# Key layer-norm variance computed in column form and spread by matmul in the setup, with a reordering of two vector steps in the main loop

A Trainium2 kernel in raw Bass, reviewed for correctness before it was run.

## The reference

~~~python
import numpy as np
import jax
import jax.numpy as jnp
def _softmax(x, axis=-1):
    return jax.nn.softmax(x, axis=axis)
def _gelu(x):
    return jax.nn.gelu(x, approximate=True)
def _silu(x):
    return jax.nn.silu(x)
def _sigmoid(x):
    return jax.nn.sigmoid(x)
def _layernorm(x, axis=-1, eps=1e-05):
    m = jnp.mean(x, axis=axis, keepdims=True)
    v = jnp.var(x, axis=axis, keepdims=True)
    return (x - m) / jnp.sqrt(v + eps)
def _scatter_add(tgt, idx, src, axis=0):
    return tgt.at[idx].add(src)
def _segment_sum(src, seg, n):
    return jax.ops.segment_sum(src, seg, n)
kernel_name = 'mk_xattn_seq_d1_seqx_r2_b31990'
def setup_inputs(seed: int=0):
    np.random.seed(seed)
    _w = jnp.asarray
    def _rec_inputs():
        import jax
        import jax.numpy as jnp
        _rk = jax.random.key(seed)
        x = -0.0003929 + 0.9999 * jax.random.normal(jax.random.fold_in(_rk, 1), (4, 2048, 512), jnp.float32)
        _lenS = 2048 - jax.random.randint(jax.random.fold_in(_rk, 7), (4,), 0, max(1, 2048 // 4) + 1, jnp.int32)
        _lenS2 = 77 - jax.random.randint(jax.random.fold_in(_rk, 8), (4,), 0, max(1, 77 // 4) + 1, jnp.int32)
        _ctx_768P = jax.random.normal(jax.random.fold_in(_rk, 11), (4, 16, 384), jnp.float32)
        _ctx_768c = jax.random.dirichlet(jax.random.fold_in(_rk, 511), 0.3 * jnp.ones((16,), jnp.float32), (4, 77))
        _ctx_768t = jnp.einsum('bsk,bkd->bsd', _ctx_768c, _ctx_768P)
        _ctx_768t = _ctx_768t * jax.lax.rsqrt(jnp.mean(jnp.square(_ctx_768t)) + 1e-12) * 0.953939
        ctx_768 = -5.15168e-05 + 0.999825 * (_ctx_768t + 0.3 * jax.random.normal(jax.random.fold_in(_rk, 611), (4, 77, 384), jnp.float32))
        return (x, ctx_768)
    x, ctx_768 = _rec_inputs()
    def _L0_xattn_setup():
        import jax, jax.numpy as jnp
        import numpy as np
        D_TEXT, D_AUDIO, D_HID = (512, 384, 512)
        EPS = 1e-05
        def layer_norm(x, gamma, beta):
            mu = jnp.mean(x, axis=-1, keepdims=True)
            var = jnp.mean(jnp.square(x - mu), axis=-1, keepdims=True)
            return (x - mu) * jax.lax.rsqrt(var + EPS) * gamma + beta
        key = jax.random.key(seed)
        ks = jax.random.split(key, 8)
        B, L, S = (16, 512, 1024)
        def xavier(k, shape):
            bound = np.sqrt(6.0 / (shape[0] + shape[1]))
            return jax.random.uniform(k, shape, jnp.float32, -bound, bound)
        return {'H_l': jax.random.normal(ks[0], (B, L, D_TEXT), jnp.float32), 'H_a': jax.random.normal(ks[1], (B, S, D_AUDIO), jnp.float32), 'W_text': xavier(ks[2], (D_TEXT, D_HID)), 'b_text': jnp.zeros((D_HID,), jnp.float32), 'W_audio': xavier(ks[3], (D_AUDIO, D_HID)), 'b_audio': jnp.zeros((D_HID,), jnp.float32), 'W_out': xavier(ks[4], (D_HID, D_HID)), 'b_out': jnp.zeros((D_HID,), jnp.float32), 'g1': jnp.ones((D_HID,), jnp.float32), 'beta1': jnp.zeros((D_HID,), jnp.float32), 'g2': jnp.ones((D_HID,), jnp.float32), 'beta2': jnp.zeros((D_HID,), jnp.float32), 'g_out': jnp.ones((D_HID,), jnp.float32), 'beta_out': jnp.zeros((D_HID,), jnp.float32)}
    _L0_xattn_all = _L0_xattn_setup()
    _L0_xattn_in = {k: v for k, v in _L0_xattn_all.items() if k in ('W_text', 'b_text', 'W_audio', 'b_audio', 'W_out', 'b_out', 'g1', 'beta1', 'g2', 'beta2', 'g_out', 'beta_out')}
    del _L0_xattn_all
    return {'x': x, 'ctx_768': ctx_768, 'L0_xattn_W_text': _L0_xattn_in['W_text'], 'L0_xattn_b_text': _L0_xattn_in['b_text'], 'L0_xattn_W_audio': _L0_xattn_in['W_audio'], 'L0_xattn_b_audio': _L0_xattn_in['b_audio'], 'L0_xattn_W_out': _L0_xattn_in['W_out'], 'L0_xattn_b_out': _L0_xattn_in['b_out'], 'L0_xattn_g1': _L0_xattn_in['g1'], 'L0_xattn_beta1': _L0_xattn_in['beta1'], 'L0_xattn_g2': _L0_xattn_in['g2'], 'L0_xattn_beta2': _L0_xattn_in['beta2'], 'L0_xattn_g_out': _L0_xattn_in['g_out'], 'L0_xattn_beta_out': _L0_xattn_in['beta_out']}
def reference(x, ctx_768, L0_xattn_W_text, L0_xattn_b_text, L0_xattn_W_audio, L0_xattn_b_audio, L0_xattn_W_out, L0_xattn_b_out, L0_xattn_g1, L0_xattn_beta1, L0_xattn_g2, L0_xattn_beta2, L0_xattn_g_out, L0_xattn_beta_out):
    import jax
    import jax.numpy as jnp
    def _L0_xattn_ref(H_l, H_a, W_text, b_text, W_audio, b_audio, W_out, b_out, g1, beta1, g2, beta2, g_out, beta_out):
        import jax, jax.numpy as jnp
        import numpy as np
        D_TEXT, D_AUDIO, D_HID = (512, 384, 512)
        EPS = 1e-05
        def layer_norm(x, gamma, beta):
            mu = jnp.mean(x, axis=-1, keepdims=True)
            var = jnp.mean(jnp.square(x - mu), axis=-1, keepdims=True)
            return (x - mu) * jax.lax.rsqrt(var + EPS) * gamma + beta
        text_p = jnp.einsum('bld,dh->blh', H_l, W_text) + b_text
        audio_p = jnp.einsum('bsd,dh->bsh', H_a, W_audio) + b_audio
        Q = layer_norm(text_p, g1, beta1)
        K = layer_norm(audio_p, g2, beta2)
        V = audio_p
        scale = 1.0 / np.sqrt(D_HID).astype(np.float32)
        scores = jnp.einsum('blh,bsh->bls', Q, K) * scale
        alpha = jax.nn.softmax(scores, axis=-1)
        H_hyper = jnp.einsum('bls,bsh->blh', alpha, V)
        H_hyper = jnp.einsum('blh,hk->blk', H_hyper, W_out) + b_out
        return layer_norm(H_hyper + H_l, g_out, beta_out)
    x = _L0_xattn_ref(x, ctx_768, L0_xattn_W_text, L0_xattn_b_text, L0_xattn_W_audio, L0_xattn_b_audio, L0_xattn_W_out, L0_xattn_b_out, L0_xattn_g1, L0_xattn_beta1, L0_xattn_g2, L0_xattn_beta2, L0_xattn_g_out, L0_xattn_beta_out)
    return x
_drawn_inputs = setup_inputs
def setup_inputs(seed=0):
    import zlib
    import numpy as np
    out = dict(_drawn_inputs(seed))
    spreads = {'L0_xattn_b_text': (0.0, 0.431),
     'L0_xattn_b_audio': (0.0, 0.1),
     'L0_xattn_b_out': (0.0, 0.1),
     'L0_xattn_g1': (1.0, 0.2),
     'L0_xattn_beta1': (0.0, 0.413),
     'L0_xattn_g2': (1.0, 0.2),
     'L0_xattn_beta2': (0.0, 0.8),
     'L0_xattn_g_out': (1.0, 0.2),
     'L0_xattn_beta_out': (0.0, 0.1)}
    factors = {}
    for name, (base, spread) in spreads.items():
        noise = np.random.default_rng([zlib.crc32(name.encode()), seed]).standard_normal(out[name].shape)
        drawn = base * np.exp(spread * noise) if base else spread * noise
        out[name] = jnp.asarray(drawn.astype(out[name].dtype))
    for name, factor in factors.items():
        out[name] = (out[name] * factor).astype(out[name].dtype)
    return out
~~~

## The kernel before

This version passed the check below.

~~~python
from contextlib import ExitStack
import concourse.bass as bass
from concourse import mybir
F32 = mybir.dt.float32
F32R = mybir.dt.float32r
ALU = mybir.AluOpType
ACT = mybir.ActivationFunctionType
AX_X = mybir.AxisListType.X
P = 128
EPS = 1e-5
def cross_attention(nc, x, ctx, w_text, b_text, w_audio, b_audio, w_out, b_out,
                    g1, beta1, g2, beta2, g_out, beta_out, out):
    B, L, D = x.shape
    _, S, DA = ctx.shape
    H = w_text.shape[1]
    KD, KA, KH = D // P, DA // P, H // P
    SCALE = float(H) ** -0.5
    assert D == H == 4 * P and DA % P == 0 and S < P
    T = 2
    ROWS = T * P
    STEPS = B * L // ROWS
    PER_BATCH = L // ROWS
    BS = B * S
    SW = S + 3
    LIN, NXBAR = S, S + 1
    YW = D - P
    WIDTH = [YW + SW] + [D - k * P + SW for k in range(1, KD)]
    OFFSET = [0, WIDTH[0] + P] + [WIDTH[0] + P + sum(WIDTH[1:k]) for k in range(2, KD)]
    DIAG0 = WIDTH[0]
    COLS = sum(WIDTH) + P
    SCORE_AT = [OFFSET[k] + WIDTH[k] - SW for k in range(KD)]
    with ExitStack() as stack:
        def sb(name, shape, dt=F32):
            return stack.enter_context(nc.sbuf_tensor(name, shape, dt))
        def sem(name):
            return stack.enter_context(nc.semaphore(name))
        psT = stack.enter_context(nc.psum_tensor("psT", [P, T, 512], F32))
        psA = stack.enter_context(nc.psum_tensor("psA", [P, T, 512], F32))
        psB = stack.enter_context(nc.psum_tensor("psB", [P, 512], F32))
        psE = stack.enter_context(nc.psum_tensor("psE", [P, 512], F32))
        psO = stack.enter_context(nc.psum_tensor("psO", [P, T, 512], F32))
        ident = sb("ident", [P, P])
        proj_hi = sb("proj_hi", [P, B, COLS], F32R)
        proj_lo = sb("proj_lo", [P, B, COLS], F32R)
        val_hi = sb("val_hi", [S, B, H], F32R)
        val_lo = sb("val_lo", [S, B, H], F32R)
        score_c = sb("score_c", [P, B, SW])
        score_d = sb("score_d", [P, B, S])
        gain = sb("gain", [P, H])
        shift = sb("shift", [P, H])
        neg_half = sb("neg_half", [P, T])
        eps_sum = sb("eps_sum", [P, T])
        xs = sb("xs", [P, B, T, D])
        x_hi = sb("x_hi", [P, 2, T, D], F32R)
        x_lo = sb("x_lo", [P, 2, T, D], F32R)
        sc = sb("sc", [P, B, T, SW])
        quad_a = sb("quad_a", [P, B, T])
        quad_b = sb("quad_b", [P, B, T])
        var = sb("var", [P, B, T])
        rstd = sb("rstd", [P, B, T])
        logits = sb("logits", [P, 2, T, S])
        neg_max = sb("neg_max", [P, B, T])
        prob = sb("prob", [P, 2, T, S])
        prob_sum = sb("prob_sum", [P, B, T])
        inv_sum = sb("inv_sum", [P, B, T])
        prob_hi = sb("prob_hi", [S, 2, T * P], F32R)
        prob_lo = sb("prob_lo", [S, 2, T * P], F32R)
        hid = sb("hid", [P, 2, T, H])
        sq_sum = sb("sq_sum", [P, B, T])
        var2 = sb("var2", [P, B, T])
        rstd2 = sb("rstd2", [P, B, T])
        shift2 = sb("shift2", [P, B, T])
        zs = sb("zs", [P, B, T, H])
        waste_dve = sb("waste_dve", [P, 4, H], mybir.dt.bfloat16)
        waste_act = sb("waste_act", [P, 2, H], mybir.dt.bfloat16)
        wt = sb("wt", [P, KD, H])
        wa = sb("wa", [P, KA, H])
        wo = sb("wo", [P, KH, H])
        cx = sb("cx", [S, B, DA])
        cxT = sb("cxT", [P, KA, BS])
        wtT = sb("wtT", [P, KH, D])
        wgT = sb("wgT", [P, KH, D])
        vec_rows = sb("vec_rows", [4 * KH, P])
        vec_cols = sb("vec_cols", [P, 4 * KH])
        g1s = sb("g1s", [P, KH])
        bt_rows = sb("bt_rows", [P, H])
        beta1_rows = sb("beta1_rows", [P, H])
        bo_rows = sb("bo_rows", [P, H])
        btT = sb("btT", [P, KH, P])
        beta1T = sb("beta1T", [P, KH, P])
        sums = sb("sums", [P, 16])
        lin = sb("lin", [P, KD])
        vT = sb("vT", [P, KH, BS])
        osums = sb("osums", [P, KH + 1])
        room = [zs[:].rearrange("p b t h -> p (b t h)"), hid[:].rearrange("p c t h -> p (c t h)")]
        used = [0, 0]
        def borrow(where, n):
            used[where] += n
            assert used[where] <= room[where].shape[1]
            return room[where][:, used[where] - n:used[where]]
        vbuf = borrow(0, B * H).rearrange("p (b h) -> p b h", b=B)[0:S]
        kSq = borrow(0, KH * BS).rearrange("p (k n) -> p k n", k=KH)
        neg_half_k = borrow(0, BS)
        kT = borrow(1, KH * BS).rearrange("p (k n) -> p k n", k=KH)
        kvar, krstd = borrow(1, BS), borrow(1, BS)
        mean_of = borrow(1, P)
        wt_loaded, wa_loaded, wo_loaded = sem("wt_loaded"), sem("wa_loaded"), sem("wo_loaded")
        ctx_loaded, vec_loaded = sem("ctx_loaded"), sem("vec_loaded")
        bt_loaded, beta1_loaded, bo_loaded = sem("bt_loaded"), sem("beta1_loaded"), sem("bo_loaded")
        gs_loaded = sem("gs_loaded")
        ident_ready, ones_ready = sem("ident_ready"), sem("ones_ready")
        cxT_psum, cxT_ready = sem("cxT_psum"), sem("cxT_ready")
        vec_psum, vec_ready = sem("vec_psum"), sem("vec_ready")
        g1s_ready = sem("g1s_ready")
        vT_psum, vT_ready = sem("vT_psum"), sem("vT_ready")
        wc_ready, wtT_psum, wtT_ready, wgT_ready = sem("wc_ready"), sem("wtT_psum"), sem("wtT_ready"), sem("wgT_ready")
        bc_ready, rowsT_psum, rowsT_ready = sem("bc_ready"), sem("rowsT_psum"), sem("rowsT_ready")
        g_psum, g_hi, g_lo = sem("g_psum"), sem("g_hi"), sem("g_lo")
        mean_psum, kc_ready, ksq_ready, kvar_psum = sem("mean_psum"), sem("kc_ready"), sem("ksq_ready"), sem("kvar_psum")
        kvar_ready, krstd_ready, kn_ready, kT_ready = sem("kvar_ready"), sem("krstd_ready"), sem("kn_ready"), sem("kT_ready")
        gain_ready = sem("gain_ready")
        osums_ready, wo_ready, bo_ready = sem("osums_ready"), sem("wo_ready"), sem("bo_ready")
        val_psum, val_ready, val_hi_ready, val_lo_ready = sem("val_psum"), sem("val_ready"), sem("val_hi_ready"), sem("val_lo_ready")
        m_psum, m_hi, m_lo, cd_psum, cd_ready = sem("m_psum"), sem("m_hi"), sem("m_lo"), sem("cd_psum"), sem("cd_ready")
        proj_ready0, extras_ready = sem("proj_ready0"), sem("extras_ready")
        dve_own, pool_own, act_own = sem("dve_own"), sem("pool_own"), sem("act_own")
        x_loaded = [[sem(f"x_loaded{b}{t}") for t in range(T)] for b in range(B)]
        out_stored = [sem(f"out_stored{b}") for b in range(B)]
        xT_psum, x_hi_ready, x_lo_ready = sem("xT_psum"), sem("x_hi_ready"), sem("x_lo_ready")
        proj_psum, sc_ready, quad_ready = sem("proj_psum"), sem("sc_ready"), sem("quad_ready")
        var_sum, var_ready, rstd_ready = sem("var_sum"), sem("var_ready"), sem("rstd_ready")
        logits_ready = sem("logits_ready")
        max_ready = sem("max_ready")
        prob_ready = sem("prob_ready")
        inv_ready, probT_psum = sem("inv_ready"), sem("probT_psum")
        prob_hi_ready, prob_lo_ready = sem("prob_hi_ready"), sem("prob_lo_ready")
        mix_psum, hid_ready, sq_ready = sem("mix_psum"), sem("hid_ready"), sem("sq_ready")
        var2_ready, rstd2_ready, shift2_ready = sem("var2_ready"), sem("rstd2_ready"), sem("shift2_ready")
        z_ready, zg_ready, out_ready = sem("z_ready"), sem("zg_ready"), sem("out_ready")
        f32 = lambda ap: ap.bitcast(F32)
        def pipeline(eng, body):
            for b in range(B):
                body(b, 0, lambda lag, b=b: b - lag >= 0)
            with eng.Fori(1, STEPS // B) as i:
                for b in range(B):
                    body(b, i, lambda lag: True)
            for b in range(B):
                body(b, STEPS // B, lambda lag, b=b: b - lag < 0)
        def wait_if_positive(eng, s, per, i, const):
            value = per * B * i + const
            if isinstance(i, int) and value <= 0:
                return
            eng.wait_ge(s, value)
        block = stack.enter_context(nc.Block())
        @block.sync
        def _(sp):
            sp.dma_start(wt[:], w_text.rearrange("(k p) h -> p k h", p=P)).then_inc(wt_loaded, 16)
            sp.dma_start(wa[:], w_audio.rearrange("(k p) h -> p k h", p=P)).then_inc(wa_loaded, 16)
            sp.dma_start(wo[:], w_out.rearrange("(k p) h -> p k h", p=P)).then_inc(wo_loaded, 16)
            for n, row in enumerate((bo_rows,)):
                sp.dma_start(row[:], b_out.rearrange("(a h) -> a h", a=1).to_broadcast([P, H])).then_inc(bo_loaded, 16)
            sp.dma_start(gain[:], g_out.rearrange("(a h) -> a h", a=1).to_broadcast([P, H])).then_inc(gs_loaded, 16)
            sp.dma_start(shift[:], beta_out.rearrange("(a h) -> a h", a=1).to_broadcast([P, H])).then_inc(gs_loaded, 16)
            def body(b, i, live):
                if live(0):
                    for t in range(T):
                        wait_if_positive(sp, hid_ready, T, i, T * (b - B) + t + 1)
                        src = x[b, bass.ds(i * ROWS, ROWS), :].rearrange("(p t) d -> p t d", t=T)[:, t, :]
                        sp.dma_start(xs[:, b, t, :], src).then_inc(x_loaded[b][t], 16)
                if live(5):
                    q, j = (b - 5) % B, i + (b - 5) // B
                    wait_if_positive(sp, out_ready, T, i, T * (b - 5) + T)
                    dst = out[q, bass.ds(j * ROWS, ROWS), :].rearrange("(p t) d -> p t d", t=T)
                    sp.dma_start(dst, zs[:, q, :, :]).then_inc(out_stored[q], 16)
            for b in range(B):
                body(b, 0, lambda lag, b=b: b - lag >= 0)
            for b in range(B):
                body(b, 1, lambda lag, b=b: B + b - lag >= 0)
            with sp.Fori(2, STEPS // B) as i:
                for b in range(B):
                    body(b, i, lambda lag: True)
            for k in range(2):
                for b in range(B):
                    body(b, STEPS // B + k, lambda lag, s=k * B + b: lag > 0 and s - lag < 0)
            for b in range(B):
                sp.wait_ge(out_stored[b], 16 * PER_BATCH)
        @block.gpsimd
        def _(pool):
            nc.gpsimd.memset(ident[:], 1.0).then_inc(pool_own, 1)
            nc.gpsimd.memset(mean_of, 1.0 / H).then_inc(ones_ready, 1)
            nc.gpsimd.memset(neg_half[:], -0.5).then_inc(pool_own, 1)
            nc.gpsimd.memset(eps_sum[:], H * EPS).then_inc(pool_own, 1)
            nc.gpsimd.memset(neg_half_k, -0.5).then_inc(pool_own, 1)
            pool.wait_ge(pool_own, 1)
            nc.gpsimd.affine_select(out=ident[:], in_=ident[:], compare_op=ALU.is_equal, fill=0.0, base=0,
                                    pattern=[[-1, P]], channel_multiplier=1).then_inc(ident_ready, 1)
            nc.gpsimd.memset(score_c[:, :, S:SW], 0.0).then_inc(extras_ready, 1)
            for buf in (proj_hi, proj_lo):
                for k in range(KD):
                    at = SCORE_AT[k]
                    nc.gpsimd.memset(f32(buf[:, :, at + S:at + SW]), 0.0).then_inc(pool_own, 1)
            pool.wait_ge(pool_own, 4 + 2 * KD)
            for k in range(KD):
                at = SCORE_AT[k] + NXBAR
                nc.gpsimd.memset(f32(proj_hi[:, :, at:at + 1]), -1.0 / D).then_inc(extras_ready, 1)
            pool.wait_ge(osums_ready, 1)
            nc.gpsimd.tensor_scalar(bo_rows[:], bo_rows[:], osums[:, KH:KH + 1], 0.0, ALU.add, ALU.add).then_inc(bo_ready, 1)
            pool.wait_ge(pool_own, 4 + 2 * KD)
            for k in range(KH):
                nc.gpsimd.tensor_scalar(wo[:, k, :], wo[:, k, :], osums[:, k:k + 1], 0.0, ALU.add, ALU.add).then_inc(wo_ready, 1)
            pool.wait_ge(kvar_ready, 1)
            nc.gpsimd.tensor_tensor(krstd, kvar, neg_half_k, ALU.pow).then_inc(krstd_ready, 1)
            pool.wait_ge(gs_loaded, 32)
            nc.gpsimd.tensor_scalar(gain[:], gain[:], float(H) ** 0.5, 0.0, ALU.mult, ALU.add).then_inc(gain_ready, 1)
            pool.wait_ge(gain_ready, 1)
            def body(b, i, live):
                if live(2):
                    q = (b - 2) % B
                    wait_if_positive(pool, var_ready, 1, i, b - 1)
                    nc.gpsimd.tensor_tensor(rstd[:, q, :], var[:, q, :], neg_half[:, 0:T], ALU.pow).then_inc(rstd_ready, 1)
                if live(4):
                    q = (b - 4) % B
                    for t in range(T):
                        wait_if_positive(pool, z_ready, T, i, T * (b - 4) + t + 1)
                        nc.gpsimd.tensor_tensor(zs[:, q, t, :], zs[:, q, t, :], gain[:], ALU.mult).then_inc(zg_ready, 1)
                if live(3):
                    q = (b - 3) % B
                    wait_if_positive(pool, sq_ready, T, i, T * (b - 3) + T)
                    nc.gpsimd.tensor_tensor(var2[:, q, :], sq_sum[:, q, :], eps_sum[:], ALU.add).then_inc(var2_ready, 1)
                    wait_if_positive(pool, var2_ready, 1, i, b - 2)
                    nc.gpsimd.tensor_tensor(rstd2[:, q, :], var2[:, q, :], neg_half[:, 0:T], ALU.pow).then_inc(rstd2_ready, 1)
                    wait_if_positive(pool, rstd2_ready, 1, i, b - 2)
                    nc.gpsimd.tensor_tensor(shift2[:, q, :], sc[:, q, :, NXBAR], rstd2[:, q, :], ALU.mult).then_inc(shift2_ready, 1)
                if live(4):
                    q = (b - 4) % B
                    for t in range(T):
                        wait_if_positive(pool, zg_ready, T, i, T * (b - 4) + t + 1)
                        nc.gpsimd.tensor_tensor(zs[:, q, t, :], zs[:, q, t, :], shift[:], ALU.add).then_inc(out_ready, 1)
            pipeline(pool, body)
        @block.scalar
        def _(act):
            act.dma_start(cx[:], ctx.rearrange("b s d -> s b d")).then_inc(ctx_loaded, 16)
            for n, v in enumerate((g1, g2, beta2, b_audio)):
                act.dma_start(vec_rows[n * KH:(n + 1) * KH, :], v.rearrange("(k p) -> k p", p=P)).then_inc(vec_loaded, 16)
            act.dma_start(bt_rows[:], b_text.rearrange("(a h) -> a h", a=1).to_broadcast([P, H])).then_inc(bt_loaded, 16)
            act.dma_start(beta1_rows[:], beta1.rearrange("(a h) -> a h", a=1).to_broadcast([P, H])).then_inc(beta1_loaded, 16)
            for k in range(KA):
                act.wait_ge(cxT_psum, k + 1)
                nc.scalar.activation(cxT[:, k, :], (psA[:, 0], psA[:, 1], psB)[k][:, 0:BS], ACT.Copy).then_inc(cxT_ready, 1)
            act.wait_ge(vec_ready, 1)
            for k in range(KH):
                act.wait_ge(vT_psum, k + 1)
                nc.scalar.activation(vT[:, k, :], (psT[:, 0], psT[:, 1], psO[:, 0], psO[:, 1])[k][:, 0:BS], ACT.Identity,
                                     bias=vec_cols[:, 3 * KH + k:3 * KH + k + 1]).then_inc(vT_ready, 1)
            act.wait_ge(wo_loaded, 16)
            act.wait_ge(bo_loaded, 16)
            for k in range(KH + 1):
                row = wo[:, k, :] if k < KH else bo_rows[:]
                if k >= 2:
                    act.wait_ge(act_own, k - 1)
                last = nc.scalar.activation(waste_act[:, k % 2, :], row, ACT.Copy, scale=-1.0 / H, accum_out=osums[:, k:k + 1])
                last.then_inc(act_own if k < KH else osums_ready, 1)
            act.wait_ge(g1s_ready, 1)
            for k in range(KH):
                act.wait_ge(wtT_ready, k + 1)
                nc.scalar.activation(wgT[:, k, :], wtT[:, k, :], ACT.Copy, scale=g1s[:, k:k + 1]).then_inc(wgT_ready, 1)
            act.wait_ge(rowsT_psum, 1)
            for k in range(KH):
                nc.scalar.activation(btT[:, k, :], psB[:, k * P:(k + 1) * P], ACT.Copy, scale=g1s[:, k:k + 1])
            act.wait_ge(rowsT_psum, 2)
            nc.scalar.activation(beta1T[:], psE[:], ACT.Copy, scale=SCALE).then_inc(rowsT_ready, 1)
            for k in range(KH):
                act.wait_ge(kc_ready, k + 1)
                nc.scalar.activation(kSq[:, k, :], kT[:, k, :], ACT.Square).then_inc(ksq_ready, 1)
            for k in range(KD):
                act.wait_ge(g_psum, k + 1)
                src = (psA[:, 0], psA[:, 1], psO[:, 0], psO[:, 1])[k]
                at = DIAG0 if k == 0 else OFFSET[k]
                last = nc.scalar.activation(proj_hi[:, 0, at:at + P], src[:, 0:P], ACT.Copy, scale=1.0 / H)
                if k < KD - 1:
                    n = D - (k + 1) * P
                    at = 0 if k == 0 else OFFSET[k] + P
                    last = nc.scalar.activation(proj_hi[:, 0, at:at + n], src[:, P:P + n], ACT.Copy, scale=2.0 / H)
                last.then_inc(g_hi, 1)
            for b in range(B):
                act.wait_ge(val_ready, b + 1)
                nc.scalar.activation(val_hi[:, b, :], vbuf[:, b, :], ACT.Copy).then_inc(val_hi_ready, 1)
            for k in range(KH):
                act.wait_ge(kn_ready, k + 1)
                nc.scalar.activation(kT[:, k, :], kT[:, k, :], ACT.Identity,
                                     bias=vec_cols[:, 2 * KH + k:2 * KH + k + 1]).then_inc(kT_ready, 1)
            for k in range(KD):
                act.wait_ge(m_psum, k + 1)
                src = (psA[:, 0], psA[:, 1], psO[:, 0], psO[:, 1])[k]
                nc.scalar.activation(proj_hi[:, :, SCORE_AT[k]:SCORE_AT[k] + S],
                                     src[:, 0:BS].rearrange("p (b s) -> p b s", b=B), ACT.Copy).then_inc(m_hi, 1)
            def hi_part(b, i, t):
                wait_if_positive(act, xT_psum, T, i, T * b + t + 1)
                wait_if_positive(act, proj_psum, T, i, T * (b - 2) + t + 1)
                nc.scalar.activation(x_hi[:, b % 2, t, :], psT[:, t, :], ACT.Copy).then_inc(x_hi_ready, 1)
            def square(b, i, t):
                q = (b - 3) % B
                wait_if_positive(act, hid_ready, T, i, T * (b - 3) + t + 1)
                wait_if_positive(act, sq_ready, T, i, T * (b - 4) + t + 1)
                nc.scalar.activation(waste_act[:, t, :], hid[:, (b - 3) % 2, t, :], ACT.Square,
                                     bias=sc[:, q, t, NXBAR:NXBAR + 1],
                                     accum_out=sq_sum[:, q, t:t + 1]).then_inc(sq_ready, 1)
            def body(b, i, live):
                if live(0):
                    hi_part(b, i, 0)
                if live(3):
                    square(b, i, 0)
                if live(2):
                    q = (b - 2) % B
                    wait_if_positive(act, max_ready, 1, i, b - 1)
                    wait_if_positive(act, probT_psum, 1, i, b - 3)
                    for t in range(T):
                        nc.scalar.activation(prob[:, b % 2, t, :], logits[:, b % 2, t, :], ACT.Exp,
                                             bias=neg_max[:, q, t:t + 1],
                                             accum_out=prob_sum[:, q, t:t + 1]).then_inc(prob_ready, 1)
                if live(3):
                    square(b, i, 1)
                if live(0):
                    hi_part(b, i, 1)
                if live(2):
                    wait_if_positive(act, probT_psum, 1, i, b - 1)
                    wait_if_positive(act, mix_psum, T, i, T * (b - 4) + T)
                    nc.scalar.activation(prob_hi[:, b % 2, :], psE[0:S, 0:T * P], ACT.Copy).then_inc(prob_hi_ready, 1)
                if live(3):
                    q = (b - 3) % B
                    wait_if_positive(act, shift2_ready, 1, i, b - 2)
                    stored = i + (b - 3) // B
                    if not isinstance(stored, int) or stored > 0:
                        act.wait_ge(out_stored[q], 16 * stored)
                    for t in range(T):
                        nc.scalar.activation(zs[:, q, t, :], hid[:, (b - 3) % 2, t, :], ACT.Identity,
                                             bias=shift2[:, q, t:t + 1], scale=rstd2[:, q, t:t + 1]).then_inc(z_ready, 1)
            pipeline(act, body)
        @block.vector
        def _(dve):
            own = [0]
            def link(ins):
                own[0] += 1
                ins.then_inc(dve_own, 1)
                dve.wait_ge(dve_own, own[0])
            dve.wait_ge(wt_loaded, 16)
            link(nc.vector.reduce_sum(sums[:, 0:KD], wt[:], axis=AX_X))
            link(nc.vector.tensor_scalar(sums[:, 0:KD], sums[:, 0:KD], -1.0 / H, None, ALU.mult))
            for k in range(KD):
                nc.vector.tensor_scalar(wt[:, k, :], wt[:, k, :], sums[:, k:k + 1], None, ALU.add).then_inc(wc_ready, 1)
            dve.wait_ge(vec_psum, 1)
            nc.vector.tensor_copy(vec_cols[:], psE[:, 0:4 * KH]).then_inc(vec_ready, 1)
            dve.wait_ge(vec_ready, 1)
            nc.vector.tensor_scalar(g1s[:], vec_cols[:, 0:KH], SCALE, None, ALU.mult).then_inc(g1s_ready, 1)
            dve.wait_ge(bt_loaded, 16)
            link(nc.vector.reduce_sum(sums[:, 4:5], bt_rows[:], axis=AX_X))
            link(nc.vector.tensor_scalar(sums[:, 4:5], sums[:, 4:5], -1.0 / H, None, ALU.mult))
            nc.vector.tensor_scalar(bt_rows[:], bt_rows[:], sums[:, 4:5], None, ALU.add).then_inc(bc_ready, 1)
            for k in range(KH):
                dve.wait_ge(wtT_psum, k + 1)
                src = (psA[:, 0], psA[:, 1], psO[:, 0], psO[:, 1])[k]
                if k >= 2:
                    dve.wait_ge(vT_ready, k + 1)
                nc.vector.tensor_copy(wtT[:, k, :], src).then_inc(wtT_ready, 1)
            dve.wait_ge(bc_ready, 1)
            dve.wait_ge(wc_ready, KD)
            nc.vector.tensor_tensor_reduce(out=waste_dve[:, 3, :], in0=bt_rows[:], in1=bt_rows[:], scale=1.0 / H, scalar=EPS,
                                           op0=ALU.mult, op1=ALU.add, accum_out=sums[:, 5:6]).then_inc(dve_own, 1)
            for k in range(KD):
                if k == KD - 1:
                    dve.wait_ge(dve_own, own[0] + 1)
                nc.vector.tensor_tensor_reduce(out=waste_dve[:, (k + 3) % 3 if k < 3 else 3, :], in0=wt[:, k, :], in1=bt_rows[:],
                                               scale=2.0 / H, scalar=0.0,
                                               op0=ALU.mult, op1=ALU.add, accum_out=lin[:, k:k + 1]).then_inc(dve_own, 1)
            own[0] += 1 + KD
            dve.wait_ge(dve_own, own[0])
            dve.wait_ge(extras_ready, 1 + KD)
            for b in range(B):
                nc.vector.tensor_copy(score_c[:, b, LIN:LIN + 1], sums[:, 5:6])
            for k in range(KD):
                at = SCORE_AT[k] + LIN
                for b in range(B):
                    last = nc.vector.tensor_copy(proj_hi[:, b, at:at + 1], lin[:, k:k + 1])
            link(last)
            for k in range(KD):
                at = SCORE_AT[k] + LIN
                for b in range(B):
                    last = nc.vector.tensor_tensor(proj_lo[:, b, at:at + 1], lin[:, k:k + 1],
                                                   f32(proj_hi[:, b, at:at + 1]), ALU.subtract)
            dve.wait_ge(mean_psum, 1)
            for k in range(KH):
                nc.vector.tensor_tensor(kT[:, k, :], vT[:, k, :], psT[:, 0, 0:BS], ALU.subtract).then_inc(kc_ready, 1)
            for k in range(KD):
                dve.wait_ge(g_hi, k + 1)
                src = (psA[:, 0], psA[:, 1], psO[:, 0], psO[:, 1])[k]
                at = DIAG0 if k == 0 else OFFSET[k]
                last = nc.vector.scalar_tensor_tensor(proj_lo[:, 0, at:at + P], src[:, 0:P], 1.0 / H,
                                                      f32(proj_hi[:, 0, at:at + P]), ALU.mult, ALU.subtract)
                if k < KD - 1:
                    n = D - (k + 1) * P
                    at = 0 if k == 0 else OFFSET[k] + P
                    last = nc.vector.scalar_tensor_tensor(proj_lo[:, 0, at:at + n], src[:, P:P + n], 2.0 / H,
                                                          f32(proj_hi[:, 0, at:at + n]), ALU.mult, ALU.subtract)
                last.then_inc(g_lo, 1)
            dve.wait_ge(kvar_psum, 1)
            nc.vector.tensor_scalar(kvar, psT[:, 1, 0:BS], EPS, None, ALU.add).then_inc(kvar_ready, 1)
            for b in range(B):
                dve.wait_ge(val_psum, b + 1)
                if b == 0:
                    dve.wait_ge(bo_ready, 1)
                src = (psB, psE)[b % 2]
                nc.vector.tensor_tensor(vbuf[:, b, :], src[0:S, :], bo_rows[0:S, :], ALU.add).then_inc(val_ready, 1)
                if b == 0:
                    dve.wait_ge(krstd_ready, 1)
                    dve.wait_ge(ksq_ready, KH)
                    for k in range(KH):
                        nc.vector.scalar_tensor_tensor(kT[:, k, :], kT[:, k, :], vec_cols[:, KH + k:KH + k + 1], krstd,
                                                       ALU.mult, ALU.mult).then_inc(kn_ready, 1)
            dve.wait_ge(g_hi, KD)
            dve.wait_ge(g_lo, KD)
            for buf in (proj_hi, proj_lo):
                for at, n in [(0, YW), (DIAG0, P)] + [(OFFSET[k], D - k * P) for k in range(1, KD)]:
                    for b in range(1, B):
                        last = nc.vector.tensor_copy(buf[:, b, at:at + n], f32(buf[:, 0, at:at + n]))
            for b in range(B):
                dve.wait_ge(val_hi_ready, b + 1)
                nc.vector.tensor_tensor(val_lo[:, b, :], vbuf[:, b, :], f32(val_hi[:, b, :]), ALU.subtract).then_inc(val_lo_ready, 1)
            dve.wait_ge(cd_psum, 1)
            nc.vector.tensor_copy(score_c[:, :, 0:S], psT[:, 0, 0:BS].rearrange("p (b s) -> p b s", b=B))
            dve.wait_ge(cd_psum, 2)
            nc.vector.tensor_copy(score_d[:], psT[:, 1, 0:BS].rearrange("p (b s) -> p b s", b=B)).then_inc(cd_ready, 1)
            for k in range(KD):
                dve.wait_ge(m_hi, k + 1)
                src = (psA[:, 0], psA[:, 1], psO[:, 0], psO[:, 1])[k]
                dst = slice(SCORE_AT[k], SCORE_AT[k] + S)
                nc.vector.tensor_tensor(proj_lo[:, :, dst], src[:, 0:BS].rearrange("p (b s) -> p b s", b=B),
                                        f32(proj_hi[:, :, dst]), ALU.subtract).then_inc(m_lo, 1)
            dve.wait_ge(m_lo, KD)
            dve.wait_ge(cd_ready, 1)
            def lo_part(b, i, t):
                wait_if_positive(dve, x_hi_ready, T, i, T * b + t + 1)
                nc.vector.tensor_tensor(x_lo[:, b % 2, t, :], psT[:, t, :], f32(x_hi[:, b % 2, t, :]),
                                        ALU.subtract).then_inc(x_lo_ready, 1)
            def quadratic(b, i, t, lag):
                q = (b - lag) % B
                wait_if_positive(dve, proj_psum, T, i, T * (b - lag) + t + 1)
                nc.vector.tensor_tensor(sc[:, q, t, :], psA[:, t, YW:YW + SW], score_c[:, q, :], ALU.add).then_inc(sc_ready, 1)
                wait_if_positive(dve, quad_ready, T, i, T * (b - lag - 1) + t + 1)
                nc.vector.tensor_tensor_reduce(out=waste_dve[:, 2 * t, 0:YW], in0=psA[:, t, 0:YW], in1=xs[:, q, t, P:D],
                                               scale=1.0, scalar=0.0, op0=ALU.mult, op1=ALU.add,
                                               accum_out=quad_a[:, q, t:t + 1])
                wait_if_positive(dve, sc_ready, T, i, T * (b - lag) + t + 1)
                nc.vector.tensor_tensor_reduce(out=waste_dve[:, 2 * t + 1, 0:P], in0=psB[:, 0:P], in1=xs[:, q, t, 0:P],
                                               scale=1.0, scalar=sc[:, q, t, LIN:LIN + 1], op0=ALU.mult, op1=ALU.add,
                                               accum_out=quad_b[:, q, t:t + 1]).then_inc(quad_ready, 1)
            def residual(b, i, t):
                q = (b - 3) % B
                wait_if_positive(dve, mix_psum, T, i, T * (b - 3) + t + 1)
                wait_if_positive(dve, inv_ready, 1, i, b - 2)
                nc.vector.scalar_tensor_tensor(hid[:, (b - 3) % 2, t, :], psO[:, t, :], inv_sum[:, q, t:t + 1],
                                               xs[:, q, t, :], ALU.mult, ALU.add).then_inc(hid_ready, 1)
            def body(b, i, live):
                if live(2):
                    q = (b - 2) % B
                    quadratic(b, i, 1, 2)
                    wait_if_positive(dve, quad_ready, T, i, T * (b - 2) + T)
                    nc.vector.tensor_tensor(var[:, q, :], quad_a[:, q, :], quad_b[:, q, :], ALU.add).then_inc(var_sum, 1)
                if live(3):
                    residual(b, i, 0)
                if live(2):
                    wait_if_positive(dve, var_sum, 1, i, b - 1)
                    nc.vector.tensor_scalar(var[:, q, :], var[:, q, :], EPS, None, ALU.max).then_inc(var_ready, 1)
                if live(0):
                    lo_part(b, i, 0)
                if live(2):
                    wait_if_positive(dve, rstd_ready, 1, i, b - 1)
                    wait_if_positive(dve, prob_ready, T, i, T * (b - 4) + T)
                    for t in range(T):
                        nc.vector.scalar_tensor_tensor(logits[:, b % 2, t, :], sc[:, q, t, 0:S], rstd[:, q, t:t + 1],
                                                       score_d[:, q, :], ALU.mult, ALU.add).then_inc(logits_ready, 1)
                    wait_if_positive(dve, logits_ready, T, i, T * (b - 2) + T)
                    nc.vector.reduce_max(neg_max[:, q, :], logits[:, b % 2, :, :], axis=AX_X, negate=True).then_inc(max_ready, 1)
                if live(3):
                    residual(b, i, 1)
                if live(2):
                    wait_if_positive(dve, prob_ready, T, i, T * (b - 2) + T)
                    nc.vector.reciprocal(inv_sum[:, q, :], prob_sum[:, q, :]).then_inc(inv_ready, 1)
                if live(1):
                    quadratic(b, i, 0, 1)
                if live(0):
                    lo_part(b, i, 1)
                if live(2):
                    wait_if_positive(dve, prob_hi_ready, 1, i, b - 1)
                    nc.vector.tensor_tensor(prob_lo[:, b % 2, :], psE[0:S, 0:T * P], f32(prob_hi[:, b % 2, :]),
                                            ALU.subtract).then_inc(prob_lo_ready, 1)
            pipeline(dve, body)
        @block.tensor
        def _(pe):
            pe.wait_ge(ident_ready, 1)
            pe.wait_ge(ctx_loaded, 16)
            for k in range(KA):
                for b in range(B):
                    last = nc.tensor.transpose((psA[:, 0], psA[:, 1], psB)[k][:, b * S:(b + 1) * S],
                                               cx[:, b, k * P:(k + 1) * P], ident[0:S, 0:S])
                last.then_inc(cxT_psum, 1)
            pe.wait_ge(vec_loaded, 64)
            nc.tensor.transpose(psE[:, 0:4 * KH], vec_rows[:], ident[0:4 * KH, 0:4 * KH]).then_inc(vec_psum, 1)
            pe.wait_ge(wa_loaded, 16)
            pe.wait_ge(cxT_ready, KA)
            for k in range(KH):
                dst = (psT[:, 0], psT[:, 1], psO[:, 0], psO[:, 1])[k]
                for j in range(KA):
                    last = nc.tensor.matmul(dst[:, 0:BS], wa[:, j, k * P:(k + 1) * P], cxT[:, j, :],
                                            start=(j == 0), stop=(j == KA - 1))
                last.then_inc(vT_psum, 1)
            pe.wait_ge(wc_ready, KD)
            for k in range(KH):
                if k >= 2:
                    pe.wait_ge(vT_ready, k + 1)
                dst = (psA[:, 0], psA[:, 1], psO[:, 0], psO[:, 1])[k]
                for j in range(KD):
                    last = nc.tensor.transpose(dst[:, j * P:(j + 1) * P], wt[:, j, k * P:(k + 1) * P], ident[:])
                last.then_inc(wtT_psum, 1)
            pe.wait_ge(bc_ready, 1)
            pe.wait_ge(vec_ready, 1)
            for k in range(KH):
                last = nc.tensor.transpose(psB[:, k * P:(k + 1) * P], bt_rows[:, k * P:(k + 1) * P], ident[:])
            last.then_inc(rowsT_psum, 1)
            pe.wait_ge(beta1_loaded, 16)
            for k in range(KH):
                last = nc.tensor.transpose(psE[:, k * P:(k + 1) * P], beta1_rows[:, k * P:(k + 1) * P], ident[:])
            last.then_inc(rowsT_psum, 1)
            pe.wait_ge(ones_ready, 1)
            pe.wait_ge(vT_ready, KH)
            for k in range(KH):
                last = nc.tensor.matmul(psT[:, 0, 0:BS], mean_of, vT[:, k, :], start=(k == 0), stop=(k == KH - 1))
            last.then_inc(mean_psum, 1)
            pe.wait_ge(wtT_ready, KH)
            for k in range(KD):
                dst = (psA[:, 0], psA[:, 1], psO[:, 0], psO[:, 1])[k]
                for h in range(KH):
                    last = nc.tensor.matmul(dst[:, 0:D - k * P], wtT[:, h, k * P:(k + 1) * P], wtT[:, h, k * P:D],
                                            start=(h == 0), stop=(h == KH - 1))
                last.then_inc(g_psum, 1)
                if k == 1:
                    pe.wait_ge(ksq_ready, KH)
                    for h in range(KH):
                        last = nc.tensor.matmul(psT[:, 1, 0:BS], mean_of, kSq[:, h, :], start=(h == 0), stop=(h == KH - 1))
                    last.then_inc(kvar_psum, 1)
            pe.wait_ge(wo_ready, KH)
            pe.wait_ge(rowsT_ready, 1)
            for b in range(B):
                if b >= 2:
                    pe.wait_ge(val_ready, b - 1)
                dst = (psB, psE)[b % 2]
                for h in range(KH):
                    last = nc.tensor.matmul(dst[0:S, :], vT[:, h, b * S:(b + 1) * S], wo[:, h, :],
                                            start=(h == 0), stop=(h == KH - 1))
                last.then_inc(val_psum, 1)
            pe.wait_ge(kT_ready, KH)
            pe.wait_ge(kvar_ready, 1)
            for n, rows in enumerate((btT, beta1T)):
                for h in range(KH):
                    last = nc.tensor.matmul(psT[:, n, 0:BS], rows[:, h, :], kT[:, h, :], start=(h == 0), stop=(h == KH - 1))
                last.then_inc(cd_psum, 1)
            pe.wait_ge(wgT_ready, KH)
            for k in range(KD):
                pe.wait_ge(g_lo, k + 1)
                dst = (psA[:, 0], psA[:, 1], psO[:, 0], psO[:, 1])[k]
                for h in range(KH):
                    last = nc.tensor.matmul(dst[:, 0:BS], wgT[:, h, k * P:(k + 1) * P], kT[:, h, :],
                                            start=(h == 0), stop=(h == KH - 1))
                last.then_inc(m_psum, 1)
            pe.wait_ge(cd_ready, 1)
            pe.wait_ge(m_lo, KD)
            pe.wait_ge(val_lo_ready, B)
            def transpose_x(b, i, t):
                pe.wait_ge(x_loaded[b][t], 16 * (i + 1))
                wait_if_positive(pe, x_lo_ready, T, i, T * (b - 1) + t + 1)
                for k in range(KD):
                    last = nc.tensor.transpose(psT[:, t, k * P:(k + 1) * P], xs[:, b, t, k * P:(k + 1) * P], ident[:])
                last.then_inc(xT_psum, 1)
            PASSES = [(a, w, k) for k in range(KD) for a, w in ((x_hi, proj_hi), (x_hi, proj_lo), (x_lo, proj_hi))]
            def project(b, i, t, first, count):
                q, par = (b - 1) % B, (b - 1) % 2
                if first == 0:
                    wait_if_positive(pe, x_lo_ready, T, i, T * (b - 1) + t + 1)
                    wait_if_positive(pe, quad_ready, T, i, T * (b - 2) + t + 1)
                for n in range(first, first + count):
                    part, w, k = PASSES[n]
                    skip = 0 if k == 0 else (k - 1) * P
                    nc.tensor.matmul(psA[:, t, skip:YW + SW], part[:, par, t, k * P:(k + 1) * P],
                                     w[:, q, OFFSET[k]:OFFSET[k] + WIDTH[k]], start=(n == 0), stop=(n == len(PASSES) - 1))
            def project_diagonal(b, i, t):
                q, par = (b - 1) % B, (b - 1) % 2
                wait_if_positive(pe, quad_ready, T, i, T * (b - 1) + t)
                for n in range(3):
                    part, w, _ = PASSES[n]
                    last = nc.tensor.matmul(psB[:, 0:P], part[:, par, t, 0:P], w[:, q, DIAG0:DIAG0 + P],
                                            start=(n == 0), stop=(n == 2))
                last.then_inc(proj_psum, 1)
            def body(b, i, live):
                half = len(PASSES) // 2
                if live(0):
                    transpose_x(b, i, 0)
                if live(1):
                    project(b, i, 0, 0, len(PASSES))
                    project_diagonal(b, i, 0)
                if live(0):
                    transpose_x(b, i, 1)
                if live(1):
                    project(b, i, 1, 0, half)
                if live(2):
                    wait_if_positive(pe, prob_ready, T, i, T * (b - 2) + T)
                    wait_if_positive(pe, prob_lo_ready, 1, i, b - 2)
                    for t in range(T):
                        last = nc.tensor.transpose(psE[0:S, t * P:(t + 1) * P], prob[:, b % 2, t, :], ident[:])
                    last.then_inc(probT_psum, 1)
                if live(1):
                    project(b, i, 1, half, len(PASSES) - half)
                    project_diagonal(b, i, 1)
                if live(2):
                    q = (b - 2) % B
                    wait_if_positive(pe, prob_lo_ready, 1, i, b - 1)
                    for t in range(T):
                        wait_if_positive(pe, hid_ready, T, i, T * (b - 3) + t + 1)
                        for n, (pr, v) in enumerate(((prob_hi, val_hi), (prob_hi, val_lo), (prob_lo, val_hi))):
                            last = nc.tensor.matmul(psO[:, t, :], pr[:, b % 2, t * P:(t + 1) * P], v[:, q, :],
                                                    start=(n == 0), stop=(n == 2))
                        last.then_inc(mix_psum, 1)
            pipeline(pe, body)
_PRE = "L0_xattn_"
_INS = ["x", "ctx_768"] + [_PRE + n for n in ("W_text", "b_text", "W_audio", "b_audio", "W_out", "b_out",
                                              "g1", "beta1", "g2", "beta2", "g_out", "beta_out")]
def kernel(**inputs):
    import numpy as _np
    import concourse.bacc as _bacc
    from concourse import mybir as _mybir
    from concourse.bass_utils import run_bass_kernel_spmd as _run
    nc = _bacc.Bacc("TRN2", target_bir_lowering=False, num_devices=1)
    arrays, args = {}, []
    for name in _INS:
        a = _np.ascontiguousarray(inputs[name])
        arrays[f"in_{name}_dram"] = a
        args.append(nc.dram_tensor(f"in_{name}_dram", a.shape, _mybir.dt.from_np(a.dtype), kind="ExternalInput").ap())
    shape = inputs["x"].shape
    args.append(nc.dram_tensor("out_dram", shape, _mybir.dt.float32, kind="ExternalOutput").ap())
    cross_attention(nc, *args)
    r = _run(nc, [arrays], core_ids=[0])
    return r.results[0]["out_dram"]
~~~

## The change

The setup should spend less on the key normalisation. The four squared key chunks are summed on the vector engine. Three one-column matmuls then put each key's variance on its own partition, so the slow `pow` on GpSimd runs on `[128, 3]` instead of `[128, 308]`. The inverse deviations are placed on a diagonal, spread over all partitions by a matmul with ones, and read straight from PSUM when the keys are scaled. In the main loop the low part of the probabilities is produced before the second low part of `x`, so the value matmuls can start earlier.

~~~diff
--- before.py
+++ after.py
@@ -20,8 +20,9 @@
     ROWS = T * P
     STEPS = B * L // ROWS
     PER_BATCH = L // ROWS
     BS = B * S
+    KEYS = [(at, min(P, BS - at)) for at in range(0, BS, P)]
     SW = S + 3
     LIN, NXBAR = S, S + 1
     YW = D - P
     WIDTH = [YW + SW] + [D - k * P + SW for k in range(1, KD)]
@@ -47,9 +48,9 @@
         score_c = sb("score_c", [P, B, SW])
         score_d = sb("score_d", [P, B, S])
         gain = sb("gain", [P, H])
         shift = sb("shift", [P, H])
-        neg_half = sb("neg_half", [P, T])
+        neg_half = sb("neg_half", [P, 4])
         eps_sum = sb("eps_sum", [P, T])
         xs = sb("xs", [P, B, T, D])
         x_hi = sb("x_hi", [P, 2, T, D], F32R)
         x_lo = sb("x_lo", [P, 2, T, D], F32R)
@@ -99,12 +100,15 @@
             assert used[where] <= room[where].shape[1]
             return room[where][:, used[where] - n:used[where]]
         vbuf = borrow(0, B * H).rearrange("p (b h) -> p b h", b=B)[0:S]
         kSq = borrow(0, KH * BS).rearrange("p (k n) -> p k n", k=KH)
-        neg_half_k = borrow(0, BS)
+        kSqSum = borrow(0, BS)
         kT = borrow(1, KH * BS).rearrange("p (k n) -> p k n", k=KH)
-        kvar, krstd = borrow(1, BS), borrow(1, BS)
         mean_of = borrow(1, P)
+        ones = borrow(1, P)
+        diag = borrow(1, BS)
+        kvar = sb("kvar", [P, 4])
+        krstd = sb("krstd", [P, 4])
         wt_loaded, wa_loaded, wo_loaded = sem("wt_loaded"), sem("wa_loaded"), sem("wo_loaded")
         ctx_loaded, vec_loaded = sem("ctx_loaded"), sem("vec_loaded")
         bt_loaded, beta1_loaded, bo_loaded = sem("bt_loaded"), sem("beta1_loaded"), sem("bo_loaded")
         gs_loaded = sem("gs_loaded")
@@ -117,9 +121,10 @@
         bc_ready, rowsT_psum, rowsT_ready = sem("bc_ready"), sem("rowsT_psum"), sem("rowsT_ready")
         g_psum, g_hi, g_lo = sem("g_psum"), sem("g_hi"), sem("g_lo")
         mean_psum, kc_ready, ksq_ready, kvar_psum = sem("mean_psum"), sem("kc_ready"), sem("ksq_ready"), sem("kvar_psum")
         kvar_ready, krstd_ready, kn_ready, kT_ready = sem("kvar_ready"), sem("krstd_ready"), sem("kn_ready"), sem("kT_ready")
-        gain_ready = sem("gain_ready")
+        gain_ready, ksqsum_ready = sem("gain_ready"), sem("ksqsum_ready")
+        diag_ready, krows_psum = sem("diag_ready"), sem("krows_psum")
         osums_ready, wo_ready, bo_ready = sem("osums_ready"), sem("wo_ready"), sem("bo_ready")
         val_psum, val_ready, val_hi_ready, val_lo_ready = sem("val_psum"), sem("val_ready"), sem("val_hi_ready"), sem("val_lo_ready")
         m_psum, m_hi, m_lo, cd_psum, cd_ready = sem("m_psum"), sem("m_hi"), sem("m_lo"), sem("cd_psum"), sem("cd_ready")
         proj_ready0, extras_ready = sem("proj_ready0"), sem("extras_ready")
@@ -187,30 +192,30 @@
         @block.gpsimd
         def _(pool):
             nc.gpsimd.memset(ident[:], 1.0).then_inc(pool_own, 1)
             nc.gpsimd.memset(mean_of, 1.0 / H).then_inc(ones_ready, 1)
+            nc.gpsimd.memset(ones, 1.0).then_inc(ones_ready, 1)
             nc.gpsimd.memset(neg_half[:], -0.5).then_inc(pool_own, 1)
             nc.gpsimd.memset(eps_sum[:], H * EPS).then_inc(pool_own, 1)
-            nc.gpsimd.memset(neg_half_k, -0.5).then_inc(pool_own, 1)
             pool.wait_ge(pool_own, 1)
             nc.gpsimd.affine_select(out=ident[:], in_=ident[:], compare_op=ALU.is_equal, fill=0.0, base=0,
                                     pattern=[[-1, P]], channel_multiplier=1).then_inc(ident_ready, 1)
             nc.gpsimd.memset(score_c[:, :, S:SW], 0.0).then_inc(extras_ready, 1)
             for buf in (proj_hi, proj_lo):
                 for k in range(KD):
                     at = SCORE_AT[k]
                     nc.gpsimd.memset(f32(buf[:, :, at + S:at + SW]), 0.0).then_inc(pool_own, 1)
-            pool.wait_ge(pool_own, 4 + 2 * KD)
+            pool.wait_ge(pool_own, 3 + 2 * KD)
             for k in range(KD):
                 at = SCORE_AT[k] + NXBAR
                 nc.gpsimd.memset(f32(proj_hi[:, :, at:at + 1]), -1.0 / D).then_inc(extras_ready, 1)
             pool.wait_ge(osums_ready, 1)
             nc.gpsimd.tensor_scalar(bo_rows[:], bo_rows[:], osums[:, KH:KH + 1], 0.0, ALU.add, ALU.add).then_inc(bo_ready, 1)
-            pool.wait_ge(pool_own, 4 + 2 * KD)
+            pool.wait_ge(pool_own, 3 + 2 * KD)
             for k in range(KH):
                 nc.gpsimd.tensor_scalar(wo[:, k, :], wo[:, k, :], osums[:, k:k + 1], 0.0, ALU.add, ALU.add).then_inc(wo_ready, 1)
             pool.wait_ge(kvar_ready, 1)
-            nc.gpsimd.tensor_tensor(krstd, kvar, neg_half_k, ALU.pow).then_inc(krstd_ready, 1)
+            nc.gpsimd.tensor_tensor(krstd[:, 0:3], kvar[:, 0:3], neg_half[:, 0:3], ALU.pow).then_inc(krstd_ready, 1)
             pool.wait_ge(gs_loaded, 32)
             nc.gpsimd.tensor_scalar(gain[:], gain[:], float(H) ** 0.5, 0.0, ALU.mult, ALU.add).then_inc(gain_ready, 1)
             pool.wait_ge(gain_ready, 1)
             def body(b, i, live):
@@ -389,8 +394,13 @@
                                                    f32(proj_hi[:, b, at:at + 1]), ALU.subtract)
             dve.wait_ge(mean_psum, 1)
             for k in range(KH):
                 nc.vector.tensor_tensor(kT[:, k, :], vT[:, k, :], psT[:, 0, 0:BS], ALU.subtract).then_inc(kc_ready, 1)
+            for k in range(1, KH):
+                dve.wait_ge(ksq_ready, k + 1)
+                if k > 1:
+                    dve.wait_ge(ksqsum_ready, k - 1)
+                nc.vector.tensor_tensor(kSqSum, kSq[:, 0, :] if k == 1 else kSqSum, kSq[:, k, :], ALU.add).then_inc(ksqsum_ready, 1)
             for k in range(KD):
                 dve.wait_ge(g_hi, k + 1)
                 src = (psA[:, 0], psA[:, 1], psO[:, 0], psO[:, 1])[k]
                 at = DIAG0 if k == 0 else OFFSET[k]
@@ -402,20 +412,26 @@
                     last = nc.vector.scalar_tensor_tensor(proj_lo[:, 0, at:at + n], src[:, P:P + n], 2.0 / H,
                                                           f32(proj_hi[:, 0, at:at + n]), ALU.mult, ALU.subtract)
                 last.then_inc(g_lo, 1)
             dve.wait_ge(kvar_psum, 1)
-            nc.vector.tensor_scalar(kvar, psT[:, 1, 0:BS], EPS, None, ALU.add).then_inc(kvar_ready, 1)
+            link(nc.vector.memset(kvar[:], 1.0))
+            for n, (at, w) in enumerate(KEYS):
+                last = nc.vector.tensor_scalar(kvar[0:w, n:n + 1], psT[0:w, 1, n:n + 1], EPS, None, ALU.add)
+            last.then_inc(kvar_ready, 1)
+            dve.wait_ge(krstd_ready, 1)
+            for n, (at, w) in enumerate(KEYS):
+                last = nc.vector.tensor_scalar(diag[0:w, at:at + w], ident[0:w, 0:w], krstd[0:w, n:n + 1], None, ALU.mult)
+            last.then_inc(diag_ready, 1)
             for b in range(B):
                 dve.wait_ge(val_psum, b + 1)
                 if b == 0:
                     dve.wait_ge(bo_ready, 1)
                 src = (psB, psE)[b % 2]
                 nc.vector.tensor_tensor(vbuf[:, b, :], src[0:S, :], bo_rows[0:S, :], ALU.add).then_inc(val_ready, 1)
                 if b == 0:
-                    dve.wait_ge(krstd_ready, 1)
-                    dve.wait_ge(ksq_ready, KH)
+                    dve.wait_ge(krows_psum, 1)
                     for k in range(KH):
-                        nc.vector.scalar_tensor_tensor(kT[:, k, :], kT[:, k, :], vec_cols[:, KH + k:KH + k + 1], krstd,
+                        nc.vector.scalar_tensor_tensor(kT[:, k, :], kT[:, k, :], vec_cols[:, KH + k:KH + k + 1], psT[:, 0, 0:BS],
                                                        ALU.mult, ALU.mult).then_inc(kn_ready, 1)
             dve.wait_ge(g_hi, KD)
             dve.wait_ge(g_lo, KD)
             for buf in (proj_hi, proj_lo):
@@ -486,14 +502,14 @@
                     wait_if_positive(dve, prob_ready, T, i, T * (b - 2) + T)
                     nc.vector.reciprocal(inv_sum[:, q, :], prob_sum[:, q, :]).then_inc(inv_ready, 1)
                 if live(1):
                     quadratic(b, i, 0, 1)
-                if live(0):
-                    lo_part(b, i, 1)
                 if live(2):
                     wait_if_positive(dve, prob_hi_ready, 1, i, b - 1)
                     nc.vector.tensor_tensor(prob_lo[:, b % 2, :], psE[0:S, 0:T * P], f32(prob_hi[:, b % 2, :]),
                                             ALU.subtract).then_inc(prob_lo_ready, 1)
+                if live(0):
+                    lo_part(b, i, 1)
             pipeline(dve, body)
         @block.tensor
         def _(pe):
             pe.wait_ge(ident_ready, 1)
@@ -529,9 +545,9 @@
             pe.wait_ge(beta1_loaded, 16)
             for k in range(KH):
                 last = nc.tensor.transpose(psE[:, k * P:(k + 1) * P], beta1_rows[:, k * P:(k + 1) * P], ident[:])
             last.then_inc(rowsT_psum, 1)
-            pe.wait_ge(ones_ready, 1)
+            pe.wait_ge(ones_ready, 2)
             pe.wait_ge(vT_ready, KH)
             for k in range(KH):
                 last = nc.tensor.matmul(psT[:, 0, 0:BS], mean_of, vT[:, k, :], start=(k == 0), stop=(k == KH - 1))
             last.then_inc(mean_psum, 1)
@@ -542,11 +558,11 @@
                     last = nc.tensor.matmul(dst[:, 0:D - k * P], wtT[:, h, k * P:(k + 1) * P], wtT[:, h, k * P:D],
                                             start=(h == 0), stop=(h == KH - 1))
                 last.then_inc(g_psum, 1)
                 if k == 1:
-                    pe.wait_ge(ksq_ready, KH)
-                    for h in range(KH):
-                        last = nc.tensor.matmul(psT[:, 1, 0:BS], mean_of, kSq[:, h, :], start=(h == 0), stop=(h == KH - 1))
+                    pe.wait_ge(ksqsum_ready, KH - 1)
+                    for n, (at, w) in enumerate(KEYS):
+                        last = nc.tensor.matmul(psT[0:w, 1, n:n + 1], kSqSum[:, at:at + w], mean_of[:, 0:1], start=True, stop=True)
                     last.then_inc(kvar_psum, 1)
             pe.wait_ge(wo_ready, KH)
             pe.wait_ge(rowsT_ready, 1)
             for b in range(B):
@@ -556,10 +572,14 @@
                 for h in range(KH):
                     last = nc.tensor.matmul(dst[0:S, :], vT[:, h, b * S:(b + 1) * S], wo[:, h, :],
                                             start=(h == 0), stop=(h == KH - 1))
                 last.then_inc(val_psum, 1)
+                if b == 0:
+                    pe.wait_ge(diag_ready, 1)
+                    for at, w in KEYS:
+                        last = nc.tensor.matmul(psT[:, 0, at:at + w], ones[0:w, :], diag[0:w, at:at + w], start=True, stop=True)
+                    last.then_inc(krows_psum, 1)
             pe.wait_ge(kT_ready, KH)
-            pe.wait_ge(kvar_ready, 1)
             for n, rows in enumerate((btT, beta1T)):
                 for h in range(KH):
                     last = nc.tensor.matmul(psT[:, n, 0:BS], rows[:, h, :], kT[:, h, :], start=(h == 0), stop=(h == KH - 1))
                 last.then_inc(cd_psum, 1)
~~~

## The check

The check is the build for the chip, then a run in the instruction-level simulator with its race detector on. The run must end, and the outputs must be finite and agree with the reference within bounds. The ways it can end:

A. it passes
B. a data race: two accesses to the same memory (SBUF, PSUM or DRAM) that nothing orders, a PSUM bank conflict among them
C. a semaphore race: a wait that different increments can meet, or an increment or clear that is not ordered with a wait and can change what the wait sees
D. deadlock or hang: instructions wait on each other for ever, whether the build finds the cycle, the simulator stops, or the run times out
E. NaN or inf turns up in an output or on the way
F. wrong values: finite, but they differ from the reference by more than the check allows
G. a read of memory that was never written or still holds another tile's data, or an access out of bounds
H. the build refuses the kernel: no space, an operand or instruction that the hardware rules do not allow, or a check of the builder such as low-precision accumulation
I. the chip stops the program with an error

## The review, before the run

Sizes: S = 77, BS = 308, KD = KH = 4, KEYS = (0,128), (128,128), (256,52).

**Borrowed space.** In `zs`, vbuf 2048 + kSq 1232 + kSqSum 308 = 3588 of 4096 floats. In `hid`, kT 1232 + mean_of 128 + ones 128 + diag 308 = 1796 of 2048. `hid` is first overwritten by `residual`, after `mix_psum`, so PE has finished with `ones` and `diag`. `zs` is overwritten by ACT even later in the same chain.

**kSqSum.** DVE waits `ksq_ready, k + 1` for k = 1..3 and `ksqsum_ready, k - 1` before each in-place add. Three increments meet PE's `ksqsum_ready, KH - 1`. The last of these waits is `ksq_ready` ≥ 4, which also replaces the deleted guard before DVE overwrites `kT`.

ACT's last waits before the squares are `rowsT_psum` and `kc_ready`, and these, like its waits before them, are met without anything behind PE's stop. PE stopping at k == 1 of the Gram loop therefore closes no cycle.

**kvar.** Each matmul gives `[w, 1]` in column n of `psT[:, 1]`. Each is its own start/stop group on different columns; a start clears written-bits, not data. By then PE has waited `vT_ready, KH`, so the bank's old reader is done.

The `kvar` memset is linked before the column writes, and `own[0]` still matches all `dve_own` increments. Rows 52..127 of column 2 hold 1.0, so `pow` reads no unwritten or non-positive value.

**Pool counts.** `pool_own` now gets 3 + 8 = 11, matching `3 + 2 * KD`; this covers `neg_half`, now four wide. `ones_ready` gets two increments and PE waits for 2.

**diag and krows.** DVE reads `krstd` after `krstd_ready`. It never waits on `ident_ready` itself, but PE does, and DVE then waits on PE's `kvar_psum`, so the order is transitive. Only the last of three DVE writes carries `diag_ready`; in-order completion covers the others, as elsewhere in the kernel.

`ones[0:w, :]` transposed times `diag` gives krstd on every partition at column at + j, which is the required layout. PE writes `psT[:, 0]` after `diag_ready`, hence after DVE read the means there. DVE finishes `diag` before waiting `val_psum`, so PE's wait inside b == 0 is satisfied. DVE's `krows_psum` wait follows a PE step needing nothing later from DVE.

**Removed `kvar_ready` wait on PE.** The second `cd` matmul overwrites `psT[:, 1]`. PE has already waited `diag_ready`, which follows DVE's read of that bank. The first overwrites `psT[:, 0]` after `kT_ready, KH`, which follows all four `kn_ready` reads. Meanwhile PE works in psB and psE, so no bank is shared.

**Operands.** The scaling takes one PSUM tensor plus SBUF inputs, which respects the Trainium skill's PSUM page limit of one PSUM tensor input per VectorE instruction. GpSimd touches only SBUF.

**Loop reorder.** `prob_lo` for step b-2 needs ACT's `prob_hi`, which follows `hi_part(b, 1)` and PE's `probT`. PE up to that point needs `x_lo_ready` T*(b-1)+2 and `quad_ready` T*(b-2)+2, both already given. The new value of `lo_part(b, 1)` is first wanted in PE's next body, by `transpose_x` and `project`. All explicit buffer guards keep their counts, in prologue and drain too.

**Numerics.** Sum of squares times 1/512, plus EPS, to the power -0.5, is the reference; all of it stays fp32.

**Least trusted: SBUF room.** The listed tensors come to about 212,292 bytes per partition before and 212,332 after (about 212,510 if padded to 32 bytes). The Trainium skill's SBUF page gives about 208 KiB usable, 212,992. It is tight, but the increment is small. The one-column fp32 matmul is the other form new to this kernel, and no shown rule forbids it.

Chances: A 90%, B 3%, C 1%, D 1%, E 0.5%, F 1.5%, G 0.5%, H 2%, I 0.5%.

Forecast: A

## The result

The version passed the check.

## Which parts matter

Each of these was run through the same check:

- the change without its part at lines 533 to 561 (from `pe.wait_ge(ones_ready, 1)`) of the kernel before: deadlocked ("DeadlockException: Deadlock detected! / simulate(): machine quiescent with 45 timeline(s) still parked — deadlock: /   core 0 I-1349: parked on DeviceAcquire { device: Engine { engine: PE, component: WAIT_STAGE }, role: OTHER, parts: DeviceParts { mask: 65535, mode: 0 } }")

## Why

**The half-applied change.** The run without lines 533 to 561 takes back every PE setup edit but keeps the DVE ones. In code order, DVE's value loop at b == 0 adds into `vbuf` and gives `val_ready` its first increment. It then stops at `dve.wait_ge(krows_psum, 1)`.

The only increment of that semaphore is PE's `last.then_inc(krows_psum, 1)`, which is missing in that run. PE finishes its matmuls for b = 0, 1 and 2, since b = 2 needs `val_ready` ≥ 1. At b = 3 it needs `val_ready` ≥ 2, an increment that stands after DVE's stopped wait. This agrees with the report of PE parked at `WAIT_STAGE`, though the message names no semaphore.

In the full version PE reaches the spread at b == 0 after `pe.wait_ge(diag_ready, 1)`. DVE signals `diag_ready` before it enters its value loop, so neither side waits on something behind the other's wait.

**Place of the sum.** PE stops inside its Gram loop at k == 1 for `ksqsum_ready, KH - 1`. DVE makes those three increments before its `g_lo` loop, and ACT makes the squares before its `g_hi` loop. Had the sum stood after the `g_lo` loop, DVE would wait for `g_hi` 3, which needs `g_psum` 3, which PE gives only after k == 1. That would be a cycle (not run).

**In-place accumulation.** Each add into `kSqSum` after the first waits for the previous one (`ksqsum_ready, k - 1`). The last one also waits for `ksq_ready` 4. ACT has therefore read all of `kT` before DVE scales it in place, and the old wait `ksq_ready, KH` could go.

**Reuse of psT.** The spread overwrites `psT[:, 0]`, which held the means. DVE reads the means in the centring loop, ahead of the `diag_ready` it gives in order. The later `cd` matmuls need `kT_ready, KH`, which follows all four `kn_ready`, so every read of the spread is over. They overwrite `psT[:, 1]` too; PE's wait on `diag_ready` already follows DVE's read of the variances. That makes the removed `kvar_ready` wait redundant.

**Three groups in one bank.** Each one-column matmul, and each spread slice, is `start=True, stop=True` on its own columns. By the Trainium skill's PSUM page, a start clears written-bits and not data. No group is left open for a later start to damage.

**The short key block.** The third block has 308 − 256 = 52 keys. `link(nc.vector.memset(kvar[:], 1.0))` fills partitions 52 to 127 of its column, so `pow` reads written values. Without the memset it would read unwritten memory (not run). `diag` itself takes only `krstd[0:w, n:n + 1]`.

**Counts.** GpSimd has one memset fewer on `pool_own`: 3 + 8 = 11, matching `3 + 2 * KD`. With the old constant 4, GpSimd would wait for a twelfth increment that never comes (not run).

**Loop order.** `prob_lo` now precedes `lo_part(b, i, 1)`. It needs `prob_hi_ready`, hence `probT_psum`. PE's path there uses `x_lo_ready` up to T·(b−1)+2, from DVE's previous body, so the moved step is not among its inputs.

The pass confirms the whole. The single partial run tests only the link between the PE and DVE edits. The redundant wait, the memset and the loop order were not tested apart, and no run gives timings.

## On a chip

The setup now rests on fp32 matmuls with a single moving column and on GpSimd's `pow` over three columns; nothing shown gives their rounding on silicon. SBUF use is about 212,332 bytes per partition against the roughly 212,992 usable that the review cites, so little room is left. Whether the shorter setup and the new loop order save time is also open, since no run shown measured it.

## The review in hindsight

The forecast was right. The deciding step was following the new semaphores through the engines' program order: "DVE finishes `diag` before waiting `val_psum`, so PE's wait inside b == 0 is satisfied. DVE's `krows_psum` wait follows a PE step needing nothing later from DVE." The deadlocked partial run removes that PE step together with the other PE setup edits, which agrees with the link being needed.

The replacement of the `ksq_ready` guard and the transitive cover for the dropped `kvar_ready` wait were also argued from named lines.

One thin spot: for the loop reorder it listed only `x_lo_ready` and `quad_ready` as PE's needs before `probT`. PE also waits there for `x_loaded[b][t]`, `prob_ready` T·(b−2)+2 and `prob_lo_ready` b−2. None needs the moved step: the loads wait for `hid_ready` of step b−4, given in DVE's previous body, DVE itself has already waited for that `prob_ready` value earlier in the body, and the `prob_lo` belongs to its previous body. A complete account would name them.

## What to carry to other kernels

When a change adds a hand-off between two engines in hand-synchronised code, find every increment behind each new wait and place both in each engine's program order; here, leaving out the PE side of the setup edits, which holds the only `krows_psum` increment, deadlocked the kernel. When a wait is deleted, name the other wait that already implies it. When an operation moves inside a loop, list every semaphore on the path to its own wait and check that none of them depends on the step it overtook.
